# A change to a kernel

A Trainium2 kernel in raw Bass. Each change is traced through the code before it is run; then its result is given, and at the end why.

## The inputs

From the reference program:

~~~python
kernel_name = 'mk_gnn_preln_d1_gnn_r8_0f360e'
_drawn_inputs = setup_inputs
def setup_inputs(seed: int=0):
    np.random.seed(seed)
    _w = jnp.asarray
    def _rec_inputs():
        import jax
        import jax.numpy as jnp
        _gk = jax.random.key(seed)
        x = -0.0009044 + 1 * jax.random.normal(jax.random.fold_in(_gk, 1), (12500, 16), jnp.float32)
        src = jax.random.randint(jax.random.fold_in(_gk, 2), (400000,), 0, 12500, jnp.int32)
        dst = jnp.minimum((12500 * jax.random.uniform(jax.random.fold_in(_gk, 3), (400000,)) ** 2.0).astype(jnp.int32), 99999)
        _o = jnp.argsort(dst, stable=True)
        src = src[_o]
        dst = dst[_o]
        edge_attr_64 = -2.32664e-05 + 0.999985 * jax.random.normal(jax.random.fold_in(_gk, 12), (400000, 64), jnp.float32)
        edge_weight1 = jax.random.uniform(jax.random.fold_in(_gk, 13), (400000, 1), jnp.float32, 0.0, 1)
        return (x, src, dst, edge_attr_64, edge_weight1)
    x, src, dst, edge_attr_64, edge_weight1 = _rec_inputs()
    def _L0_gnn_setup():
        import jax, jax.numpy as jnp
        import numpy as np
        N_NODES = 12500
        N_EDGES = 800000
        H = 16
        RF_DIM = 64
        key = jax.random.key(seed)
        ks = jax.random.split(key, 7)
        feat = jax.random.normal(ks[0], (N_NODES, H), dtype=jnp.float32)
        review_feat = jax.random.normal(ks[1], (N_EDGES, RF_DIM), dtype=jnp.float32)
        edge_w = jax.random.uniform(ks[2], (N_EDGES, 1), dtype=jnp.float32)
        src_idx = jax.random.randint(ks[3], (N_EDGES,), 0, N_NODES, dtype=jnp.int32)
        dst_idx = jax.random.randint(ks[4], (N_EDGES,), 0, N_NODES, dtype=jnp.int32)
        b1 = float(np.sqrt(6.0 / (H + H)))
        W_node = jax.random.uniform(ks[5], (H, H), minval=-b1, maxval=b1, dtype=jnp.float32)
        b2 = float(np.sqrt(6.0 / (H + RF_DIM)))
        W_review = jax.random.uniform(ks[6], (H, RF_DIM), minval=-b2, maxval=b2, dtype=jnp.float32)
        return {'feat': feat, 'review_feat': review_feat, 'edge_w': edge_w, 'src_idx': src_idx, 'dst_idx': dst_idx, 'W_node': W_node, 'W_review': W_review}
    _L0_gnn_all = _L0_gnn_setup()
    _L0_gnn_in = {k: v for k, v in _L0_gnn_all.items() if k in ('W_node', 'W_review')}
    del _L0_gnn_all
    return {'x': x, 'src': src, 'dst': dst, 'edge_attr_64': edge_attr_64, 'edge_weight1': edge_weight1, 'L0_gnn_W_node': _L0_gnn_in['W_node'], 'L0_gnn_W_review': _L0_gnn_in['W_review']}
def setup_inputs(seed=0):
    import zlib
    import numpy as np
    out = dict(_drawn_inputs(seed))
    spreads = {}
    factors = {}
    for name, (base, spread) in spreads.items():
        noise = np.random.default_rng([zlib.crc32(name.encode()), seed]).standard_normal(out[name].shape)
        drawn = base * np.exp(spread * noise) if base else spread * noise
        out[name] = jnp.asarray(drawn.astype(out[name].dtype))
    for name, factor in factors.items():
        out[name] = (out[name] * factor).astype(out[name].dtype)
    return out
~~~

## The kernel

This version passes the check below. Parts that the changes do not touch are left out, as marked.

~~~python
from contextlib import ExitStack
import concourse.bass as bass
from concourse import mybir
ALU = mybir.AluOpType
ACT = mybir.ActivationFunctionType
AX = mybir.AxisListType
F32 = mybir.dt.float32
I32 = mybir.dt.int32
F16 = mybir.dt.float16
U8 = mybir.dt.uint8
P = 128
J = 5
GROUP = J * P
WINDOW = 64
EPS = 1e-5
BANK = 512
LISTS = 125
CHUNK = 25 * P
GATHERED = 10
SORTED = 15
GROUPS = LISTS // J
CHUNKS = 98
NA = 4
LOW = NA * P
STEPS = 16
RANKS = P // STEPS
WIDTH = (4, 6, 7, 7, 7, 8, 8, 8, 8, 8, 8, 8, 7, 7, 6, 5)
BACK = (12.0, 10.0, 12.0, 13.0, 12.0, 14.5, 15.0, 15.5, 16.25, 17.5, 17.0, 16.5, 15.0, 16.0, 14.0, 13.0)
WIDEST = 8
COPIES = [sum(w > WIDEST // 2 for w in WIDTH[:x]) for x in range(STEPS + 1)]
FOLD = WIDEST // 2
SHIFT = 2 * NA
ROUNDS_SRC = 12
def start_of(j):
    x = j // RANKS
    return int(min(max((49 * (2 * j + 1)) / 128 - BACK[x], 0) // 1, CHUNKS - NA * WIDTH[x]))
START = [start_of(j) for j in range(P)]
BLOCKS = STEPS // 2
COLS = 2 * RANKS
HOT = COLS * LISTS + 4
SCALE = 8192.0
ROUNDER = float(3 << 22)
RS = 5
RP = 8
RH = 4
SUMS = [[]] + [list(range(25 * (x - 1) // 15, 25 * x // 15)) for x in range(1, STEPS)]
REST = GATHERED * GROUPS - SORTED * STEPS
PER_PHASE = STEPS + GROUPS
def step_of(g):
    return [y for y in range(STEPS) if g in SUMS[y]][0]
def place_p(x, last):
    return min(x, REST if last else x) + sum(len(SUMS[y]) for y in range(x))
def place_s(g, last):
    x = step_of(g)
    return min(x + 1, REST if last else x + 1) + g
def bass_gnn_preln(
# ... lines 57 to 60 left out
    edge_attr: bass.AP,
    edge_weight: bass.AP,
    w_node: bass.AP,
    w_review: bass.AP,
    out: bass.AP,
):
    N, H = x.shape
    E, R = edge_attr.shape
    F = R + H
    FS = R + 2 * H
    C = LISTS
    NP = N // C
    TILES = E // P
    NG = TILES // J
    NQ = GATHERED * GROUPS
    NSG = SORTED * GROUPS
    QT = GATHERED * LISTS
    NPAD = CHUNKS * P
    assert E == C * CHUNK and TILES == (GATHERED + SORTED) * LISTS and N == C * NP
    assert N <= NPAD <= N + WINDOW and REST > 0
    h_ext = nc.dram_tensor("h_ext", (2 * NPAD, H), F32, kind="Internal").ap()
    low_dram = nc.dram_tensor("low_dram", (1, SORTED * P * LISTS + 4), F16, kind="Internal").ap()
    base_dram = nc.dram_tensor("base_dram", (2, NG), F32, kind="Internal").ap()
    BLOCK = 32
    QB = NPAD // (4 * BLOCK)
    ROUNDS = 7
    RB = QB // ROUNDS
    LAST = (N - 3 * QB * BLOCK) // BLOCK
    REST_ROWS = N - (3 * QB + LAST) * BLOCK
    assert QB == ROUNDS * RB and 0 < REST_ROWS and QB - RB < LAST < QB
    def by_blocks(dram, sbuf, low, high):
        for q in range(4):
            end = high if q < 3 else min(high, LAST)
            first = q * QB
            yield (dram[(first + low) * BLOCK:(first + end) * BLOCK, :].rearrange("(k p) f -> p k f", p=BLOCK),
                   sbuf[q * BLOCK:(q + 1) * BLOCK, low:end, :])
        if high == QB:
            yield (dram[N - REST_ROWS:N, :], sbuf[3 * BLOCK:3 * BLOCK + REST_ROWS, LAST, :])
    with ExitStack() as ctx:
        def sb(name, shape, dt=F32):
            return ctx.enter_context(nc.sbuf_tensor(name, shape, dt))
        def sem(name):
            return ctx.enter_context(nc.semaphore(name))
        acc_raw = sb("acc", [P, N + WINDOW])
        acc = acc_raw[0:FS, :]
        base_row = acc_raw[FS:FS + 1, 0:NG].bitcast(I32)
        rel_t = sb("rel_t", [P, TILES])
        wgt_t = sb("wgt_t", [P, TILES])
        idx_t = sb("idx_t", [P, QT], I32)
        pos_t = sb("pos_t", [P, SORTED, GROUPS, J + 1], F16)
        digit0 = sb("digit0", [C, SORTED, P], F16)
        digit_now = sb("digit_now", [C, SORTED, P], F16)
        table = sb("table", [P, 2, CHUNKS, H], F16)
        ident = sb("ident", [P, P])
        mask = sb("mask", [C, WIDEST, P], U8)
        low_all = sb("low_all", [P, 2, HOT], F16)
        big = sb("big", [P, 2 * NA * HOT // 2 + P * H])
        masked = sb("masked", [C, RANKS, FOLD, H])
        hot = big[:, 0:NA * HOT].bitcast(F16).rearrange("p (k a n) -> p k a n", k=2, a=NA)
        found_h = big[0:C, NA * HOT:NA * HOT + P * H].rearrange("p (j f) -> p j f", f=H)
        src_f = big[0:C, 0:CHUNK]
# ... lines 122 to 128 left out
        out_sb = big[:, at + QB * H:at + 2 * QB * H].rearrange("p (k f) -> p k f", f=H)
        turned_back = big[:, NA * HOT:NA * HOT + 2 * RB * BLOCK].rearrange("p (i k f) -> p i k f", i=2, f=BLOCK)
        assert at + 2 * QB * H <= NA * HOT
        key_a = src_f[:, GATHERED * P:].rearrange("p (u j) -> p u j", j=P)
        by_rank_raw = sb("by_rank", [P, LISTS * H])
        by_rank = by_rank_raw[:].bitcast(F16).rearrange("p (i f l) -> p i f l", i=2, f=H)
        key_b = by_rank_raw[0:C, 0:SORTED * P].rearrange("p (u j) -> p u j", j=P)
        node = wgt_f[:, 0:SORTED * P].rearrange("p (u j) -> p u j", j=P)
        temp = dst_f[:, 0:SORTED * P].rearrange("p (u j) -> p u j", j=P)
        low_sb = by_rank_raw[:, 0:SORTED * LISTS // 2 + 1].bitcast(F16)[:, 0:SORTED * LISTS].rearrange("p (u l) -> p u l", l=LISTS)
        mid = sb("mid", [P, RS * J * (FS + WINDOW + WINDOW // 2)])
        vals_s = mid[:, 0:RS * J * FS].rearrange("p (s j f) -> p s j f", s=RS, f=FS)
        sel_s = mid[:, RS * J * FS:RS * J * (FS + WINDOW)].rearrange("p (s j w) -> p s j w", s=RS, w=WINDOW)
        hit_s = mid[:, RS * J * (FS + WINDOW):].bitcast(F16).rearrange("p (s j w) -> p s j w", s=RS, w=WINDOW)
        x_sb = mid[0:C, 0:NP * H].rearrange("p (i f) -> p i f", f=H)
        xc = mid[0:C, NP * H:2 * NP * H].rearrange("p (i f) -> p i f", f=H)
        sq = mid[0:C, 2 * NP * H:3 * NP * H].rearrange("p (i f) -> p i f", f=H)
        vals_p = sb("vals_p", [P, RP, J, F])
        sel_p = sb("sel_p", [P, RH, J, WINDOW])
        hit_p = sb("hit_p", [P, RH, J, WINDOW], F16)
        perm_raw = sb("perm", [P, RS * P * (J + 1) // 2])
        perm = perm_raw[:].bitcast(F16).rearrange("p (s e q) -> p s e q", s=RS, q=J + 1)
        h_rows = perm_raw[:, 0:CHUNKS * H]
        iota_i = sel_p[:, 0, 0:2, :].rearrange("p j w -> p (j w)").bitcast(I32)
        back_row = sel_p[:, 0, 2:4, :].rearrange("p j w -> p (j w)")
        start_row = sel_p[:, 3, 0:2, :].rearrange("p j w -> p (j w)")
        stat = sel_p[0:C, 1:3].rearrange("p s j w -> p (s j w)")[:, 0:4 * NP].rearrange("p (k i) -> p k i", k=4)
        iota = sb("iota", [P, P])
        edge_no = sb("edge_no", [P, P, J + 1], F16)
        own_i = sb("own_i", [P, NA], I32)
        own = sb("own", [P, NA])
        digit = sb("digit", [P, WIDEST], F16)
        width_row = sb("width_row", [P, P])
        top_row = sb("top_row", [P, P])
        zeros = sb("zeros", [P, H])
        ones = sb("ones", [P, P])
        w_rows = sb("w_rows", [H, FS])
        w_cols = sb("w_cols", [FS, BLOCK])
        span = sb("span", [C, 3, J])
        span_row = low_all[0:1].rearrange("p k n -> p (k n)").bitcast(F32)[:, 0:2 * NG].rearrange("p (k g) -> p k g", k=2)
        reach = sb("reach", [1, 4])
        reach_i = sb("reach_i", [1, 1], I32)
        over = sb("over", [P, 2])
        turn = sb("turn", [P, 8])
        turn_i = sb("turn_i", [1, 1], I32)
        count_p = sb("count_p", [P, 1])
        count_s = sb("count_s", [P, 1])
        h_only = sb("h_only", [P, 1])
        found = [ctx.enter_context(nc.psum_tensor(f"found{i}", [P, 2 * BANK], F32)) for i in range(2)]
        seg = [ctx.enter_context(nc.psum_tensor(f"seg{i}", [P, BANK], F32)) for i in range(2)]
        edge_h = [ctx.enter_context(nc.psum_tensor(f"edge_h{i}", [P, BANK], F32)) for i in range(2)]
        HP = J * 2 * H
        turn_bank = [found[0][:, 0:BANK], found[0][:, BANK:2 * BANK], found[1][:, 0:BANK], found[1][:, BANK:2 * BANK]]
# ... lines 182 to 186 left out
        w_in = sem("w_in")
# ... lines 188 to 205 left out
        turned = sem("turned")
        placed = sem("placed")
        low_stored = sem("low_stored")
        w_scaled = sem("w_scaled")
        w_placed = sem("w_placed")
        pass_open = sem("pass_open")
        begun_sp, begun_pool, begun_act, begun_dve, begun_pe = [sem(f"begun_{e}") for e in ("sp", "pool", "act", "dve", "pe")]
        next_step = sem("next_step")
        NEXT = 20
# ... lines 215 to 220 left out
        masked_low = sem("masked_low")
        masked_in = sem("masked_in")
        folded = sem("folded")
        chosen = sem("chosen")
        ranks_turned = sem("ranks_turned")
        rank_top = sem("rank_top")
        rank_in = sem("rank_in")
        perm_in = sem("perm_in")
        unsorted = sem("unsorted")
        h_placed = sem("h_placed")
        ea_s = [sem(f"ea_s{s}") for s in range(RS)]
        ea_p = [sem(f"ea_p{s}") for s in range(RP)]
        h_in = [sem(f"h_in{s}") for s in range(RP)]
        hit_s_in = sem("hit_s_in")
        hit_p_in = sem("hit_p_in")
        sel_s_in = sem("sel_s_in")
        sel_p_in = sem("sel_p_in")
        summed_s = sem("summed_s")
        summed_p = sem("summed_p")
        acc_step = sem("acc_step")
        over_found = sem("over_found")
        over_all = sem("over_all")
# ... lines 243 to 249 left out
        PARTS = 4
# ... lines 251 to 253 left out
        FIRST_REL = len(idx_parts)
        FIRST_WGT = FIRST_REL + len(tile_parts)
        FIRST_W = FIRST_WGT + len(tile_parts)
        FIRST_POS = FIRST_W + 1
        FIRST_LOW = FIRST_POS + len(rank_parts)
        TURNS = FIRST_LOW + len(rank_parts)
        HALF_F = H // 2
        def groups_ahead(x):
            return SUMS[x + 2] if x + 2 < STEPS else SUMS[x + 2 - STEPS]
        def groups_unsorted(x):
            return SUMS[x + 1] if x + 1 < STEPS else []
        def seg_p(x):
            return seg[x % 2][0:F, 0:WINDOW]
        def seg_s(g):
            x = step_of(g)
            n = 1 + g - SUMS[x][0]
            return seg[x % 2][0:FS, n * WINDOW:(n + 1) * WINDOW]
        def edge_of(g):
            x = step_of(g)
            n = g - SUMS[x][0]
            return edge_h[(x + 1) % 2][:, n * HP:(n + 1) * HP]
        def passes_on(eng):
            eng.wait_ge(reach_done, 1)
            return eng.value_load(reach_i[0:1, 0:1], min_val=1, max_val=ROUNDS_SRC * (N // WINDOW + 1))
        @block.sync
        def _(sp):
            sp.dma_start(x_sb, x.rearrange("(p i) f -> p i f", p=C)).then_inc(x_in, 16)
            sp.dma_start(src_i.rearrange("p (u e) -> p u e", e=P), src.rearrange("(u p e) -> p u e", p=C, e=P)).then_inc(src_in, 16)
            sp.dma_start(dst_i, dst.rearrange("(c e) -> c e", c=C)).then_inc(dst_in, 16)
            sp.dma_start(wgt_f, edge_weight.rearrange("(c e) o -> c (e o)", c=C)).then_inc(wgt_in, 16)
            sp.dma_start(w_rows[:, 0:R], w_review).then_inc(w_in, 16)
            sp.dma_start(w_rows[:, R:F], w_node).then_inc(w_in, 16)
            sp.dma_start(w_rows[:, F:FS], w_node).then_inc(w_in, 16)
            sp.wait_ge(zeros_made, 1)
            for i in range(2):
                sp.dma_start(h_ext[i * NPAD + N:(i + 1) * NPAD, :], zeros[0:NPAD - N, :]).then_inc(h_second, 16)
            sp.dma_start(low_dram[:, SORTED * P * LISTS:], zeros[0:1, 0:2].bitcast(F16)).then_inc(low_stored, 16)
            sp.wait_ge(h_done, 1)
            sp.dma_start(h_ext[0:N, :].rearrange("(p i) f -> p i f", p=C), xc).then_inc(h_stored, 16)
            sp.dma_start(h_ext[NPAD:NPAD + N, :].rearrange("(p i) f -> p i f", p=C), xc).then_inc(h_second, 16)
            sp.wait_ge(span_done, 1)
            sp.dma_start(base_dram.rearrange("k (c s) -> c k s", c=C), span[:, 0:2, :]).then_inc(span_out, 16)
# ... lines 296 to 300 left out
            def load_low(u, b, slot):
                nc.sync.dma_start(low_all[:, slot, :], low_dram[:, bass.ds(u * (P * LISTS) + b * (COLS * LISTS), HOT)].to_broadcast([P, HOT])
                             ).then_inc(low_in[slot], 16)
            def load_s(u, g):
                rows = edge_attr[bass.ds((u + GATHERED) * (LISTS * P) + g * GROUP, GROUP), :]
                sp.dma_start(vals_s[:, g % RS, :, 0:R], rows.rearrange("(j e) f -> e j f", j=J)).then_inc(ea_s[g % RS], 16)
            def load_p(q, slot):
                rows = edge_attr[bass.ds(q * GROUP, GROUP), :]
                sp.dma_start(vals_p[:, slot, :, 0:R], rows.rearrange("(j e) f -> e j f", j=J)).then_inc(ea_p[slot], 16)
            end = sp.alloc_register("end_sp")
            sp.reg_mov(end, 1 << 20)
            with sp.Fori(0, end) as ps:
# ... lines 313 to 321 left out
                def low_ahead(u, x, next_u):
                    b = x // 2
                    sp.wait_ge(hot_in, ps * (SORTED * BLOCKS) + u * BLOCKS + b + 2)
                    sp.sem_inc(begun_sp, 1)
                    if b + 3 < BLOCKS:
                        load_low(u, b + 3, (b + 1) % 2)
                    else:
                        load_low(next_u, b + 3 - BLOCKS, (b + 1) % 2)
                def sums_p(q, x):
                    sp.wait_ge(summed_p, ps * NQ + q + 1)
                    sp.sem_inc(begun_sp, 1)
                    load_p(q + RP, x % RP)
                def sums_s(u, g):
                    sp.wait_ge(summed_s, ps * NSG + u * GROUPS + g + 1)
                    sp.sem_inc(begun_sp, 1)
                    if g + RS < GROUPS:
                        load_s(u, g + RS)
                    else:
                        load_s(u + 1, g + RS - GROUPS)
# ... lines 341 to 378 left out
        def _(pool):
            nc.gpsimd.memset(ident[:], 0.0).then_inc(ident_zero, 1)
            nc.gpsimd.memset(h_only[:], 1.0).then_inc(ident_zero, 1)
            pool.wait_ge(ident_zero, 2)
# ... lines 383 to 398 left out
            nc.gpsimd.memset(pos_t[:], 0.0).then_inc(made, 1)
            nc.gpsimd.memset(acc, 0.0).then_inc(acc_step, 1)
            pool.wait_ge(h_stored, 16)
            pool.wait_ge(placed, FIRST_REL)
            end = pool.alloc_register("end_pool")
            pool.reg_mov(end, 1 << 20)
# ... lines 405 to 420 left out
        def _(act):
            act.wait_ge(src_in, 16)
            nc.scalar.copy(src_f, src_i).then_inc(src_float, 1)
            act.wait_ge(var_done, 1)
            nc.scalar.activation(stat[:, 2, :], stat[:, 1, :], ACT.Sqrt, scale=1.0 / (SCALE * SCALE)).then_inc(std_done, 1)
            def place(n, dest, blocks):
                act.wait_ge(turned, n + 1)
                nc.scalar.copy(dest, turn_bank[n % 4][:, 0:blocks * C].rearrange("p (k c) -> p k c", c=C)).then_inc(placed, 1)
            act.wait_ge(made, 1)
            by_list = idx_t[:].rearrange("p (k c) -> p k c", c=C)
            for i, (k, m) in enumerate(idx_parts):
                place(i, by_list[:, k:k + m, :], m)
            rel_by_chunk = rel_t[:].rearrange("p (c k) -> p k c", c=C)
            for i, (k, m) in enumerate(tile_parts):
                place(FIRST_REL + i, rel_by_chunk[:, k:k + m, :], m)
            wgt_by_chunk = wgt_t[:].rearrange("p (c k) -> p k c", c=C)
            for i, (k, m) in enumerate(tile_parts):
                place(FIRST_WGT + i, wgt_by_chunk[:, k:k + m, :], m)
            act.wait_ge(turned, FIRST_W + 1)
            nc.scalar.copy(w_cols[:, 0:H], turn_bank[FIRST_W % 4][0:FS, 0:H]).then_inc(placed, 1)
            for i, (k, m) in enumerate(rank_parts):
                n = FIRST_POS + i
                act.wait_ge(turned, n + 1)
                nc.scalar.copy(pos_t[:, k:k + m, :, 0:J],
                               turn_bank[n % 4][:, 0:m * C].rearrange("p (k g q) -> p k g q", g=GROUPS, q=J)).then_inc(placed, 1)
            for i, (k, m) in enumerate(rank_parts):
                place(FIRST_LOW + i, low_sb[:, k:k + m, :], m)
            act.wait_ge(placed, TURNS)
            nc.scalar.dma_start(low_dram[0:1, 0:SORTED * P * LISTS].rearrange("o (u j l) -> (o j) u l", u=SORTED, l=LISTS), low_sb
                                ).then_inc(low_stored, 16)
# ... lines 451 to 461 left out
            with act.Fori(0, end) as ps:
                def weigh(sel, hit, tile):
                    for j in range(J):
                        last = nc.scalar.activation(sel[:, j, :], hit[:, j, :], ACT.Copy, scale=wgt_t[:, bass.ds(tile + j, 1)])
                    return last
                def sel_of_p(q, x):
                    act.wait_ge(hit_p_in, ps * NQ + q + 1)
                    weigh(sel_p[:, x % RH], hit_p[:, x % RH], q * J).then_inc(sel_p_in, 1)
                def sel_of_s(u, g):
                    act.wait_ge(hit_s_in, ps * NSG + u * GROUPS + g + 1)
                    weigh(sel_s[:, g % RS], hit_s[:, g % RS], u * LISTS + (QT + g * J)).then_inc(sel_s_in, 1)
                def place_h(u, g):
                    act.wait_ge(unsorted, ps * NSG + u * GROUPS + SUMS[step_of(g)][-1] + 1)
                    nc.scalar.copy(vals_s[:, g % RS, :, R:FS],
                                   edge_of(g).rearrange("p (q f) -> p q f", f=2 * H)).then_inc(h_placed, 1)
                def round_ranks(u):
                    for i in range(2):
                        act.wait_ge(ranks_turned, ps * (2 * SORTED) + u * 2 + i + 1)
                        nc.scalar.copy(by_rank[:, 0, i * HALF_F:(i + 1) * HALF_F, :],
                                       found[i][:].rearrange("p (f l) -> p f l", l=P)[:, :, 0:C]).then_inc(rank_top, 1)
                act.wait_ge(pass_open, ps + 1)
                act.wait_ge(h_back, ps * 16 + 16)
                nc.scalar.copy(table[:, 0].rearrange("p k f -> p (k f)"), h_rows).then_inc(top_done, 1)
                sel_of_p(0, 0)
                sel_of_p(1, 1)
# ... lines 487 to 512 left out
        def _(dve):
            steps = [0]
            def link(ins):
                steps[0] += 1
                ins.then_inc(chain, 1)
                dve.wait_ge(chain, steps[0])
# ... lines 519 to 524 left out
            link(nc.vector.tensor_reduce(stat[:, 0, :], sq, AX.X, ALU.add))
            nc.vector.tensor_scalar(stat[:, 1, :], stat[:, 0, :], 1.0 / H, EPS, ALU.mult, ALU.add).then_inc(var_done, 1)
            dve.wait_ge(std_done, 1)
            link(nc.vector.reciprocal(stat[:, 3, :], stat[:, 2, :]))
            nc.vector.scalar_tensor_tensor(out=xc, in0=xc, scalar=0.0,
                                           in1=stat[:, 3, :].unsqueeze(2).to_broadcast([C, NP, H]),
                                           op0=ALU.max, op1=ALU.mult).then_inc(h_done, 1)
            dve.wait_ge(dst_in, 16)
            link(nc.vector.tensor_scalar(dst_f, dst_i, float(N), None, ALU.min))
            by_group = dst_f.rearrange("c (s e) -> c s e", s=J)
            link(nc.vector.tensor_reduce(span[:, 0, :], by_group, AX.X, ALU.min))
            link(nc.vector.tensor_reduce(span[:, 2, :], by_group, AX.X, ALU.max))
            nc.vector.tensor_tensor(span[:, 1, :], span[:, 2, :], span[:, 0, :], ALU.subtract).then_inc(span_done, 1)
            nc.vector.tensor_tensor(by_group, by_group, span[:, 0, :].unsqueeze(2).to_broadcast([C, J, GROUP]),
                                    ALU.subtract).then_inc(rel_done, 1)
            dve.wait_ge(w_in, 48)
            nc.vector.tensor_scalar(w_rows[:, R:FS], w_rows[:, R:FS], 1.0 / SCALE, None, ALU.mult).then_inc(w_scaled, 1)
            dve.wait_ge(made, 1)
            dve.wait_ge(src_float, 1)
            link(nc.vector.tensor_copy(iota[:], iota_i))
            link(nc.vector.scalar_tensor_tensor(out=key_a, in0=key_a, scalar=float(P),
                                                in1=iota[0:C, :].unsqueeze(1).to_broadcast([C, SORTED, P]),
                                                op0=ALU.mult, op1=ALU.add))
            here, there = key_a, key_b
            width = 2
            while width <= P:
# ... lines 551 to 578 left out
            link(nc.vector.tensor_scalar(reach[:, 1:2], reach[:, 1:2], 1.0, None, ALU.add))
            dve.wait_ge(turned, FIRST_W)
            link(nc.vector.tensor_scalar(node, key_a, 1.0 / P, 0.5 / P - 0.5, ALU.mult, ALU.add))
            link(nc.vector.tensor_scalar(node, node, ROUNDER, None, ALU.add))
            link(nc.vector.tensor_scalar(node, node, ROUNDER, None, ALU.subtract))
            nc.vector.scalar_tensor_tensor(out=key_b, in0=node, scalar=float(-P), in1=key_a, op0=ALU.mult, op1=ALU.add).then_inc(pos_done, 1)
            dve.wait_ge(pos_done, 1)
            link(nc.vector.tensor_tensor(node, node, start_row[0:C, :].unsqueeze(1).to_broadcast([C, SORTED, P]), ALU.subtract))
# ... lines 587 to 590 left out
            link(nc.vector.tensor_scalar(temp, temp, ROUNDER, None, ALU.subtract))
            nc.vector.scalar_tensor_tensor(out=key_a, in0=temp, scalar=float(-LOW), in1=node, op0=ALU.mult, op1=ALU.add).then_inc(low_done, 1)
            nc.vector.tensor_copy(digit0[:], temp)
            link(nc.vector.tensor_copy(digit_now[:], temp))
            nc.vector.tensor_copy(own[:], own_i[:])
            nc.vector.tensor_copy(digit[:], iota[:, 0:WIDEST])
            link(nc.vector.tensor_copy(edge_no[:], iota[:].unsqueeze(2).to_broadcast([P, P, J + 1])))
            dve.wait_ge(placed, TURNS)
            def hot_column(k, a):
                return nc.vector.tensor_scalar(hot[:, k, a, :], low_all[:, k, :], own[:, a:a + 1], None, ALU.is_equal)
# ... lines 601 to 606 left out
            with dve.Fori(0, end) as ps:
                def make_hot(u, x):
                    b = x // 2 + 1
                    if x % 2 == 0:
                        ahead = ps * (SORTED * BLOCKS // 2 * 16) + u * (BLOCKS // 2 * 16) + (b // 2 * 16 + 16)
                        dve.wait_ge(low_in[b % 2], ahead)
                        hot_column(b % 2, 0)
                        hot_column(b % 2, 1)
                    else:
                        hot_column(b % 2, 2)
                        hot_column(b % 2, 3).then_inc(hot_in, 1)
                def mark(u):
                    nc.vector.tensor_tensor(mask[:], digit_now[:, bass.ds(u, 1), :].rearrange("p o j -> p (o j)").unsqueeze(1).to_broadcast([C, WIDEST, P]),
                                            digit[0:C, :].unsqueeze(2).to_broadcast([C, WIDEST, P]), ALU.is_equal).then_inc(mask_in, 1)
                def masks_of(x, low, high):
                    return mask[:, low:high, x * RANKS:(x + 1) * RANKS].rearrange("p b j -> p j b").unsqueeze(3).to_broadcast([C, RANKS, high - low, H])
                def rows_of(x, low, high):
                    return found[x % 2][0:C, :].rearrange("p (j b f) -> p j b f", j=RANKS, f=H)[:, :, low:high, :]
                def mask_low(u, x):
                    before = ps * (SORTED * STEPS) + u * STEPS + x
                    dve.wait_ge(found_in, before + 1)
                    if x == 0:
                        dve.wait_ge(mask_in, ps * SORTED + u + 1)
                    dve.wait_ge(chosen, before)
                    nc.vector.tensor_tensor(masked[:], rows_of(x, 0, FOLD), masks_of(x, 0, FOLD), ALU.mult).then_inc(masked_low, 1)
                def copy_high(u, x):
                    if WIDTH[x] == FOLD:
                        return
                    dve.wait_ge(masked_low, ps * (SORTED * STEPS) + u * STEPS + (x + 1))
                    dve.sem_inc(begun_dve, 1)
                    nc.vector.copy_predicated(masked[:, :, 0:WIDTH[x] - FOLD, :], masks_of(x, FOLD, WIDTH[x]), rows_of(x, FOLD, WIDTH[x])).then_inc(masked_in, 1)
                def fold_four(u, x):
                    if WIDTH[x] == FOLD:
                        dve.wait_ge(masked_low, ps * (SORTED * STEPS) + u * STEPS + (x + 1))
                    else:
                        dve.wait_ge(masked_in, ps * (SORTED * COPIES[STEPS]) + u * COPIES[STEPS] + COPIES[x + 1])
                    nc.vector.tensor_tensor(masked[:, :, 0:2, :], masked[:, :, 0:2, :], masked[:, :, 2:4, :], ALU.add).then_inc(folded, 1)
                def fold_two(u, x):
                    dve.wait_ge(folded, ps * (SORTED * STEPS) + u * STEPS + (x + 1))
                    nc.vector.tensor_tensor(found_h[:, x * RANKS:(x + 1) * RANKS, :], masked[:, :, 0, :], masked[:, :, 1, :], ALU.add).then_inc(chosen, 1)
                def find_hits(hit, tile):
                    return nc.vector.tensor_tensor(hit, iota[:, 0:WINDOW].unsqueeze(1).to_broadcast([P, J, WINDOW]),
                                                   rel_t[:, bass.ds(tile, J)].unsqueeze(2).to_broadcast([P, J, WINDOW]), ALU.is_equal)
                def hits_p(q, x):
                    find_hits(hit_p[:, x % RH], q * J).then_inc(hit_p_in, 1)
                def hits_s(u, g):
                    find_hits(hit_s[:, g % RS], u * LISTS + (QT + g * J)).then_inc(hit_s_in, 1)
                def make_perm(u, g):
                    nc.vector.tensor_tensor(perm[:, g % RS], edge_no[:],
                                            pos_t[:, bass.ds(u, 1), g, :].to_broadcast([P, P, J + 1]),
                                            ALU.is_equal).then_inc(perm_in, 1)
                def add_p(q, x, before):
                    base = dve.value_load(base_row[0:1, bass.ds(q, 1)], min_val=0, max_val=N)
                    dve.wait_ge(summed_p, ps * NQ + q + 1)
                    dve.wait_ge(acc_step, before)
                    window = acc[0:F, bass.ds(base, WINDOW)]
                    nc.vector.scalar_tensor_tensor(out=window, in0=seg_p(x),
                                                   scalar=count_p[0:F, 0:1], in1=window, op0=ALU.mult, op1=ALU.add).then_inc(acc_step, 1)
                def add_s(u, g, before):
                    base = dve.value_load(base_row[0:1, bass.ds(u * GROUPS + (NQ + g), 1)], min_val=0, max_val=N)
                    dve.wait_ge(summed_s, ps * NSG + u * GROUPS + SUMS[step_of(g)][-1] + 1)
                    dve.wait_ge(acc_step, before)
                    window = acc[:, bass.ds(base, WINDOW)]
                    nc.vector.scalar_tensor_tensor(out=window, in0=seg_s(g),
                                                   scalar=count_s[0:FS, 0:1], in1=window, op0=ALU.mult, op1=ALU.add).then_inc(acc_step, 1)
                def split_ranks(u):
                    for i in range(2):
                        dve.wait_ge(ranks_turned, ps * (2 * SORTED) + u * 2 + i + 1)
                        dve.wait_ge(rank_top, ps * (2 * SORTED) + u * 2 + i + 1)
                        fs = slice(i * HALF_F, (i + 1) * HALF_F)
                        nc.vector.tensor_tensor(by_rank[:, 1, fs, :],
                                                found[i][:].rearrange("p (f l) -> p f l", l=P)[:, :, 0:C],
                                                by_rank[:, 0, fs, :], ALU.subtract).then_inc(rank_in, 1)
                dve.wait_ge(top_done, ps + 1)
                nc.vector.tensor_tensor(table[:, 1].rearrange("p k f -> p (k f)"), h_rows,
                                        table[:, 0].rearrange("p k f -> p (k f)"), ALU.subtract).then_inc(table_done, 1)
                added = ps * NG + 1
                hits_p(0, 0)
                hits_p(1, 1)
# ... lines 686 to 708 left out
                with dve.Fori(0, SORTED - 1) as t:
                    added_t = dve.snap(ps * NG + t * PER_PHASE + (STEPS + 1))
                    u = t + 1
                    def add_of_p(x):
                        if SUMS[x]:
                            dve.wait_ge(summed_s, ps * NSG + t * GROUPS + SUMS[x][-1] + 1)
                            dve.sem_inc(begun_dve, 1)
                        add_p((t + 1) * STEPS + x, x, added_t + place_p(x, False))
                    def add_of_s(x, n):
                        if n < len(SUMS[x]):
                            add_s(t, SUMS[x][n], added_t + place_s(SUMS[x][n], False))
                    mark(u)
                    for step in range(STEPS):
                        if step:
                            mask_low(u, step - 1)
                            copy_high(u, step - 1)
                        make_hot(u, step)
                        if step:
                            fold_four(u, step - 1)
                        if step:
                            add_of_p(step - 1)
                            fold_two(u, step - 1)
                        for g in groups_unsorted((step + 1) % STEPS):
                            make_perm(t if step + 1 < STEPS else t + 1, g)
                        if step:
                            add_of_s(step - 1, 0)
                        hits_p((t + 1) * STEPS + (step + 2), step + 2)
# ... lines 736 to 746 left out
                    split_ranks(u)
                added = ps * NG + (STEPS + 1 + (SORTED - 1) * PER_PHASE)
                u = SORTED - 1
                nxt = [1]
                def after(ins):
                    nxt[0] += 1
                    ins.then_inc(next_step, 1)
                    dve.wait_ge(next_step, ps * NEXT + nxt[0])
                    dve.sem_inc(begun_dve, 1)
                for step in range(STEPS + 1):
                    if step:
                        if SUMS[step - 1]:
                            dve.wait_ge(summed_s, ps * NSG + u * GROUPS + SUMS[step - 1][-1] + 1)
                            dve.sem_inc(begun_dve, 1)
                        if step - 1 < REST:
                            add_p(SORTED * STEPS + step - 1, step - 1, added + place_p(step - 1, True))
                        for g in SUMS[step - 1]:
                            add_s(u, g, added + place_s(g, True))
                    if step + 1 < STEPS:
                        for g in groups_unsorted(step + 1):
# ... lines 767 to 777 left out
                    if step == 4:
# ... lines 779 to 789 left out
                        after(nc.vector.tensor_scalar(turn[:, 4:5], turn[:, 0:1], -2.0, None, ALU.mult))
                        after(nc.vector.tensor_scalar(turn[:, 5:6], turn[:, 6:7], -2000.0, -2.0, ALU.mult, ALU.add))
                        after(nc.vector.tensor_scalar(top_row[:], width_row[:], turn[:, 5:6], None, ALU.add))
                        after(nc.vector.tensor_scalar(digit_now[:], digit0[:], turn[0:C, 4:5], None, ALU.add))
                        after(nc.vector.tensor_tensor(beyond, digit_now[:], top_row[0:C, :].unsqueeze(1).to_broadcast([C, SORTED, P]), ALU.is_lt))
                        after(nc.vector.scalar_tensor_tensor(out=digit_now[:], in0=beyond, scalar=100.0, in1=digit_now[:], op0=ALU.mult, op1=ALU.add))
                    if step == STEPS - 2:
                        dve.wait_ge(hit_s_in, ps * NSG + NSG)
                        dve.wait_ge(hit_p_in, ps * NQ + NQ)
                        after(nc.vector.tensor_scalar(rel_t[:], rel_t[:], turn[:, 3:4], None, ALU.subtract))
                dve.wait_ge(acc_step, ps * NG + NG + 1)
                after(nc.vector.tensor_copy(count_p[:], turn[:, 6:7]))
                after(nc.vector.tensor_tensor(count_s[:], turn[:, 6:7], h_only[:], ALU.max))
                after(nc.vector.tensor_scalar(base_row, base_row, turn[FS:FS + 1, 3:4], float(N), ALU.add, ALU.min))
                assert nxt[0] == NEXT, nxt
                dve.wait_ge(x_again, ps * (16 * 5) + 16 * 5)
                dve.sem_inc(pass_open, 1)
                dve.wait_ge(reach_done, ps + 1)
                dve.sem_inc(begun_dve, 1)
                dve.reg_load(end, reach_i[0:1, 0:1])
            for r in range(ROUNDS):
                dve.wait_ge(product, r + 1)
                back = turned_back[:, r % 2]
                if r >= 2:
                    dve.wait_ge(out_done, r - 1)
                nc.vector.transpose(back.rearrange("p k f -> p (k f)"), result[r][:, 0:RB * BLOCK]).then_inc(back_done, 1)
                dve.wait_ge(back_done, r + 1)
                blocks = slice(r * RB, (r + 1) * RB)
# ... lines 818 to 820 left out
        def _(pe):
            pe.wait_ge(ident_done, 1)
            turns = [0]
            def turn_blocks(tiles):
                n = turns[0]
                turns[0] += 1
                if n >= 4:
                    pe.wait_ge(placed, n - 3)
                for q, tile in enumerate(tiles):
                    last = nc.tensor.transpose(turn_bank[n % 4][:, q * C:(q + 1) * C], tile, ident[0:C, 0:C])
                last.then_inc(turned, 1)
            pe.wait_ge(src_float, 1)
            for k, m in idx_parts:
                turn_blocks([src_f[:, (k + q) * P:(k + q + 1) * P] for q in range(m)])
            pe.wait_ge(rel_done, 1)
            for k, m in tile_parts:
                turn_blocks([dst_f[:, (k + q) * P:(k + q + 1) * P] for q in range(m)])
            pe.wait_ge(wgt_in, 16)
            for k, m in tile_parts:
                turn_blocks([wgt_f[:, (k + q) * P:(k + q + 1) * P] for q in range(m)])
            pe.wait_ge(w_scaled, 1)
            pe.wait_ge(placed, FIRST_W - 3)
            nc.tensor.transpose(turn_bank[FIRST_W % 4][0:FS, 0:H], w_rows[:], ident[0:H, 0:H]).then_inc(turned, 1)
            turns[0] += 1
            pe.wait_ge(pos_done, 1)
            for k, m in rank_parts:
                turn_blocks([key_b[:, k + q, :] for q in range(m)])
            pe.wait_ge(low_done, 1)
            for k, m in rank_parts:
                turn_blocks([key_a[:, k + q, :] for q in range(m)])
            pe.wait_ge(placed, TURNS)
            end = pe.alloc_register("end_pe")
            pe.reg_mov(end, 1 << 20)
            with pe.Fori(0, end) as ps:
# ... lines 855 to 872 left out
                def turn_ranks(u):
                    for i in range(2):
                        pe.wait_ge(chosen, ps * (SORTED * STEPS) + u * STEPS + STEPS)
                        for f in range(HALF_F):
                            last = nc.tensor.transpose(found[i][:, f * P:f * P + C], found_h[:, :, i * HALF_F + f], ident[0:C, 0:C])
                        last.then_inc(ranks_turned, 1)
                def unsort(u, g):
                    pe.wait_ge(perm_in, ps * NSG + u * GROUPS + g + 1)
                    for q in range(J):
                        last = nc.tensor.matmul(edge_of(g)[:, q * 2 * H:(q + 1) * 2 * H], perm[:, g % RS, :, q],
                                                by_rank[:, :, :, g * J + q].rearrange("p i f -> p (i f)"), start=True, stop=True)
                    last.then_inc(unsorted, 1)
                def sum_p(q, turn_of_slot, x):
                    pe.wait_ge(sel_p_in, ps * NQ + q + 1)
                    slot = x % RP
                    in_pass = -(-(NQ - slot) // RP)
                    pe.wait_ge(ea_p[slot], ps * (in_pass * 16) + turn_of_slot * 16 + 16)
                    pe.wait_ge(h_in[slot], ps * (in_pass * J * 16) + turn_of_slot * (J * 16) + J * 16)
                    for j in range(J):
                        last = nc.tensor.matmul(seg_p(x), vals_p[:, slot, j, :], sel_p[:, x % RH, j, :],
                                                start=(j == 0), stop=(j == J - 1))
                    last.then_inc(summed_p, 1)
                def sum_s(u, g):
                    pe.wait_ge(sel_s_in, ps * NSG + u * GROUPS + g + 1)
                    pe.wait_ge(ea_s[g % RS], ps * (NSG // RS * 16) + u * (GROUPS // RS * 16) + (g // RS * 16 + 16))
                    pe.wait_ge(h_placed, ps * NSG + u * GROUPS + g + 1)
                    for j in range(J):
                        last = nc.tensor.matmul(seg_s(g), vals_s[:, g % RS, j, :], sel_s[:, g % RS, j, :],
                                                start=(j == 0), stop=(j == J - 1))
                    last.then_inc(summed_s, 1)
                def bank_free(before, x, last):
                    if x >= 2:
                        added = (place_s(SUMS[x - 2][-1], last) if SUMS[x - 2] else place_p(x - 2, last)) + 1
                        pe.wait_ge(acc_step, before + added)
                pe.wait_ge(pass_open, ps + 1)
                pe.wait_ge(table_done, ps + 1)
                for step in range(STEPS):
                    look_up(0, step)
                    if step >= 2:
                        pe.wait_ge(acc_step, ps * NG + (1 + step - 1))
                    sum_p(step, step // RP, step)
                turn_ranks(0)
# ... lines 915 to 930 left out
                for step in range(STEPS):
# ... lines 932 to 938 left out
                    if step == 2:
                        pe.wait_ge(over_found, ps + 1)
                        nc.tensor.matmul(found[0][:, 0:1], ones[0:C, :], over[0:C, 0:1], start=True, stop=True).then_inc(over_all, 1)
                pe.wait_ge(reach_done, ps + 1)
                pe.sem_inc(begun_pe, 1)
                pe.reg_load(end, reach_i[0:1, 0:1])
            loops = passes_on(pe)
            pe.wait_ge(acc_step, loops * NG + 1)
            for r in range(ROUNDS):
                for q in range(4):
# ... lines 949 to 953 left out
_INS = ["x", "src", "dst", "edge_attr_64", "edge_weight1", "L0_gnn_W_node", "L0_gnn_W_review"]
_OUTS = [((12500, 16), "float32")]
def kernel(**inputs):
# ... lines 957 to 962 left out
    for name in _INS:
        a = _np.ascontiguousarray(inputs[name])
        arrays[f"in_{name}_dram"] = a
        args.append(nc.dram_tensor(f"in_{name}_dram", a.shape, _mybir.dt.from_np(a.dtype), kind="ExternalInput").ap())
    for i, (shape, dtype) in enumerate(_OUTS):
        dt = _mybir.dt.from_np(_np.dtype(dtype))
        args.append(nc.dram_tensor(f"out_{i}_dram", shape, dt, kind="ExternalOutput").ap())
# ... lines 970 to 974 left out
~~~

## The check

Each version is built for the chip and then run in the instruction-level simulator with its race detector on. The run must end, and the outputs must be finite and agree with the reference within bounds. A version can fail by a data race, a semaphore race, a deadlock, NaN or inf, wrong values, a read of memory that it has not written, or a refusal by the build. The simulator fills memory that was never written with NaN and refuses most reads of bytes that still belong to an earlier tile.

## Change 1, to the kernel above

~~~diff
--- before.py
+++ after.py
@@ -67,7 +67,6 @@
     N, H = x.shape
     E, R = edge_attr.shape
     F = R + H
-    FS = R + 2 * H
     C = LISTS
     NP = N // C
     TILES = E // P
@@ -101,9 +100,10 @@
             return ctx.enter_context(nc.sbuf_tensor(name, shape, dt))
         def sem(name):
             return ctx.enter_context(nc.semaphore(name))
+        ROW_PART = 96
         acc_raw = sb("acc", [P, N + WINDOW])
-        acc = acc_raw[0:FS, :]
-        base_row = acc_raw[FS:FS + 1, 0:NG].bitcast(I32)
+        acc = acc_raw[0:F, :]
+        base_row = acc_raw[ROW_PART:ROW_PART + 1, 0:NG].bitcast(I32)
         rel_t = sb("rel_t", [P, TILES])
         wgt_t = sb("wgt_t", [P, TILES])
         idx_t = sb("idx_t", [P, QT], I32)
@@ -136,13 +136,13 @@
         node = wgt_f[:, 0:SORTED * P].rearrange("p (u j) -> p u j", j=P)
         temp = dst_f[:, 0:SORTED * P].rearrange("p (u j) -> p u j", j=P)
         low_sb = by_rank_raw[:, 0:SORTED * LISTS // 2 + 1].bitcast(F16)[:, 0:SORTED * LISTS].rearrange("p (u l) -> p u l", l=LISTS)
-        mid = sb("mid", [P, RS * J * (FS + WINDOW + WINDOW // 2)])
-        vals_s = mid[:, 0:RS * J * FS].rearrange("p (s j f) -> p s j f", s=RS, f=FS)
-        sel_s = mid[:, RS * J * FS:RS * J * (FS + WINDOW)].rearrange("p (s j w) -> p s j w", s=RS, w=WINDOW)
-        hit_s = mid[:, RS * J * (FS + WINDOW):].bitcast(F16).rearrange("p (s j w) -> p s j w", s=RS, w=WINDOW)
+        mid = sb("mid", [P, RS * J * (F + WINDOW + WINDOW // 2)])
+        vals_s = mid[:, 0:RS * J * F].rearrange("p (s j f) -> p s j f", s=RS, f=F)
+        sel_s = mid[:, RS * J * F:RS * J * (F + WINDOW)].rearrange("p (s j w) -> p s j w", s=RS, w=WINDOW)
+        hit_s = mid[:, RS * J * (F + WINDOW):].bitcast(F16).rearrange("p (s j w) -> p s j w", s=RS, w=WINDOW)
         x_sb = mid[0:C, 0:NP * H].rearrange("p (i f) -> p i f", f=H)
         xc = mid[0:C, NP * H:2 * NP * H].rearrange("p (i f) -> p i f", f=H)
-        sq = mid[0:C, 2 * NP * H:3 * NP * H].rearrange("p (i f) -> p i f", f=H)
+        sq = by_rank_raw[0:C, 0:NP * H].rearrange("p (i f) -> p i f", f=H)
         vals_p = sb("vals_p", [P, RP, J, F])
         sel_p = sb("sel_p", [P, RH, J, WINDOW])
         hit_p = sb("hit_p", [P, RH, J, WINDOW], F16)
@@ -162,8 +162,8 @@
         top_row = sb("top_row", [P, P])
         zeros = sb("zeros", [P, H])
         ones = sb("ones", [P, P])
-        w_rows = sb("w_rows", [H, FS])
-        w_cols = sb("w_cols", [FS, BLOCK])
+        w_rows = sb("w_rows", [H, F])
+        w_cols = sb("w_cols", [F, BLOCK])
         span = sb("span", [C, 3, J])
         span_row = low_all[0:1].rearrange("p k n -> p (k n)").bitcast(F32)[:, 0:2 * NG].rearrange("p (k g) -> p k g", k=2)
         reach = sb("reach", [1, 4])
@@ -227,6 +227,7 @@
         rank_in = sem("rank_in")
         perm_in = sem("perm_in")
         unsorted = sem("unsorted")
+        top_placed = sem("top_placed")
         h_placed = sem("h_placed")
         ea_s = [sem(f"ea_s{s}") for s in range(RS)]
         ea_p = [sem(f"ea_p{s}") for s in range(RP)]
@@ -267,7 +268,7 @@
         def seg_s(g):
             x = step_of(g)
             n = 1 + g - SUMS[x][0]
-            return seg[x % 2][0:FS, n * WINDOW:(n + 1) * WINDOW]
+            return seg[x % 2][0:F, n * WINDOW:(n + 1) * WINDOW]
         def edge_of(g):
             x = step_of(g)
             n = g - SUMS[x][0]
@@ -283,7 +284,6 @@
             sp.dma_start(wgt_f, edge_weight.rearrange("(c e) o -> c (e o)", c=C)).then_inc(wgt_in, 16)
             sp.dma_start(w_rows[:, 0:R], w_review).then_inc(w_in, 16)
             sp.dma_start(w_rows[:, R:F], w_node).then_inc(w_in, 16)
-            sp.dma_start(w_rows[:, F:FS], w_node).then_inc(w_in, 16)
             sp.wait_ge(zeros_made, 1)
             for i in range(2):
                 sp.dma_start(h_ext[i * NPAD + N:(i + 1) * NPAD, :], zeros[0:NPAD - N, :]).then_inc(h_second, 16)
@@ -437,7 +437,7 @@
             for i, (k, m) in enumerate(tile_parts):
                 place(FIRST_WGT + i, wgt_by_chunk[:, k:k + m, :], m)
             act.wait_ge(turned, FIRST_W + 1)
-            nc.scalar.copy(w_cols[:, 0:H], turn_bank[FIRST_W % 4][0:FS, 0:H]).then_inc(placed, 1)
+            nc.scalar.copy(w_cols[:, 0:H], turn_bank[FIRST_W % 4][0:F, 0:H]).then_inc(placed, 1)
             for i, (k, m) in enumerate(rank_parts):
                 n = FIRST_POS + i
                 act.wait_ge(turned, n + 1)
@@ -472,8 +472,8 @@
                     weigh(sel_s[:, g % RS], hit_s[:, g % RS], u * LISTS + (QT + g * J)).then_inc(sel_s_in, 1)
                 def place_h(u, g):
                     act.wait_ge(unsorted, ps * NSG + u * GROUPS + SUMS[step_of(g)][-1] + 1)
-                    nc.scalar.copy(vals_s[:, g % RS, :, R:FS],
-                                   edge_of(g).rearrange("p (q f) -> p q f", f=2 * H)).then_inc(h_placed, 1)
+                    nc.scalar.copy(vals_s[:, g % RS, :, R:F],
+                                   edge_of(g).rearrange("p (q i f) -> p q i f", i=2, f=H)[:, :, 0, :]).then_inc(top_placed, 1)
                 def round_ranks(u):
                     for i in range(2):
                         act.wait_ge(ranks_turned, ps * (2 * SORTED) + u * 2 + i + 1)
@@ -537,8 +537,8 @@
             nc.vector.tensor_tensor(span[:, 1, :], span[:, 2, :], span[:, 0, :], ALU.subtract).then_inc(span_done, 1)
             nc.vector.tensor_tensor(by_group, by_group, span[:, 0, :].unsqueeze(2).to_broadcast([C, J, GROUP]),
                                     ALU.subtract).then_inc(rel_done, 1)
-            dve.wait_ge(w_in, 48)
-            nc.vector.tensor_scalar(w_rows[:, R:FS], w_rows[:, R:FS], 1.0 / SCALE, None, ALU.mult).then_inc(w_scaled, 1)
+            dve.wait_ge(w_in, 32)
+            nc.vector.tensor_scalar(w_rows[:, R:F], w_rows[:, R:F], 1.0 / SCALE, None, ALU.mult).then_inc(w_scaled, 1)
             dve.wait_ge(made, 1)
             dve.wait_ge(src_float, 1)
             link(nc.vector.tensor_copy(iota[:], iota_i))
@@ -668,7 +668,11 @@
                     dve.wait_ge(acc_step, before)
                     window = acc[:, bass.ds(base, WINDOW)]
                     nc.vector.scalar_tensor_tensor(out=window, in0=seg_s(g),
-                                                   scalar=count_s[0:FS, 0:1], in1=window, op0=ALU.mult, op1=ALU.add).then_inc(acc_step, 1)
+                                                   scalar=count_s[0:F, 0:1], in1=window, op0=ALU.mult, op1=ALU.add).then_inc(acc_step, 1)
+                def add_low(u, g):
+                    dve.wait_ge(top_placed, ps * NSG + u * GROUPS + SUMS[step_of(g)][-1] + 1)
+                    parts = edge_of(g).rearrange("p (q i f) -> p q i f", i=2, f=H)
+                    nc.vector.tensor_tensor(vals_s[:, g % RS, :, R:F], parts[:, :, 1, :], vals_s[:, g % RS, :, R:F], ALU.add).then_inc(h_placed, 1)
                 def split_ranks(u):
                     for i in range(2):
                         dve.wait_ge(ranks_turned, ps * (2 * SORTED) + u * 2 + i + 1)
@@ -723,6 +727,8 @@
                             mask_low(u, step - 1)
                             copy_high(u, step - 1)
                         make_hot(u, step)
+                        for g in SUMS[step]:
+                            add_low(t, g)
                         if step:
                             fold_four(u, step - 1)
                         if step:
@@ -754,6 +760,9 @@
                     dve.wait_ge(next_step, ps * NEXT + nxt[0])
                     dve.sem_inc(begun_dve, 1)
                 for step in range(STEPS + 1):
+                    if step < STEPS:
+                        for g in SUMS[step]:
+                            add_low(u, g)
                     if step:
                         if SUMS[step - 1]:
                             dve.wait_ge(summed_s, ps * NSG + u * GROUPS + SUMS[step - 1][-1] + 1)
@@ -800,7 +809,7 @@
                 dve.wait_ge(acc_step, ps * NG + NG + 1)
                 after(nc.vector.tensor_copy(count_p[:], turn[:, 6:7]))
                 after(nc.vector.tensor_tensor(count_s[:], turn[:, 6:7], h_only[:], ALU.max))
-                after(nc.vector.tensor_scalar(base_row, base_row, turn[FS:FS + 1, 3:4], float(N), ALU.add, ALU.min))
+                after(nc.vector.tensor_scalar(base_row, base_row, turn[ROW_PART:ROW_PART + 1, 3:4], float(N), ALU.add, ALU.min))
                 assert nxt[0] == NEXT, nxt
                 dve.wait_ge(x_again, ps * (16 * 5) + 16 * 5)
                 dve.sem_inc(pass_open, 1)
@@ -840,7 +849,7 @@
                 turn_blocks([wgt_f[:, (k + q) * P:(k + q + 1) * P] for q in range(m)])
             pe.wait_ge(w_scaled, 1)
             pe.wait_ge(placed, FIRST_W - 3)
-            nc.tensor.transpose(turn_bank[FIRST_W % 4][0:FS, 0:H], w_rows[:], ident[0:H, 0:H]).then_inc(turned, 1)
+            nc.tensor.transpose(turn_bank[FIRST_W % 4][0:F, 0:H], w_rows[:], ident[0:H, 0:H]).then_inc(turned, 1)
             turns[0] += 1
             pe.wait_ge(pos_done, 1)
             for k, m in rank_parts:
~~~

### Trace

1. The hunks, in order.
 - `FS` goes. `ROW_PART = 96`; `acc` covers partitions 0:80, and `base_row` names partition 96.
 - `mid` shrinks; `vals_s` slots hold F = 80 columns, `sel_s` and `hit_s` shift, and `sq` moves to `by_rank_raw`.
 - `w_rows` and `w_cols` shrink to F.
 - New semaphore `top_placed`.
 - `seg_s` has F rows.
 - The third `w_rows` DMA goes.
 - The `w_cols` copy reads 0:F.
 - `place_h` copies only part 0 and increments `top_placed`.
 - `w_in` wait 48 becomes 32; scaling covers R:F.
 - `add_s` uses `count_s[0:F]`; new DVE `add_low` increments `h_placed`.
 - `add_low` is called in the `t` loop and in the last phase.
 - The `turn` row becomes ROW_PART; the PE weight transpose writes 0:F.

2. Sizes. R = 64, H = 16, F = 80, old FS = 96. `ROW_PART` equals old FS, so `base_row` stays on the same partition, and `turn[96:97]` starts there too. The memset of `acc` now stops at partition 80; partitions 80 to 95 have no printed reader. No printed line still says `FS`. `mid` is 25*(80+96) = 4400 columns: `vals_s` 0:2000, `sel_s` 2000:3600, `hit_s` 3600:4400. SBUF use falls.

3. Does the new overlay inside `mid` clash with setup data? `x_sb` is 0:1600 and `xc` 1600:3200, inside 4400. `xc` is read by the SP DMAs into `h_ext`. It overlaps `vals_s` slot 4 (1600:2000) and `sel_s` slots 0 to 3 (2000:3280). Formerly it overlapped `vals_s` slots 3 and 4 and `sel_s` slots 0 to 2. The earliest `sel_s` write is slot 0 in both layouts, and the first overlapped `vals_s` load is later than before. The exact SP wait for `h_second` is in left-out lines; the change does not move a conflicting first write earlier there. Pool awaits `h_stored`, which also follows `xc`.

4. Is `sq` safe in `by_rank_raw`? Its row has LISTS*H = 2000 fp32, and `sq` needs 100*16 = 1600 on 125 partitions. `link(nc.vector.tensor_reduce(stat[:, 0, :], sq, ...))` makes DVE wait for that reader through `chain`. The sort on DVE writes `key_b` afterwards, and ACT writes `low_sb` only after later turns. The overlay has its ordering.

5. Weights. Two DMAs now increment `w_in` by 16 each, total 32, and DVE waits for 32, so both have completed. The transpose of `w_rows` [16, 80] gives [80, 16], read as `[0:F, 0:H]`. One copy of `w_node` must serve one h per edge. Formerly the top and low halves occupied 32 rows with two weight copies; now they are added first and use one. In exact arithmetic this is the same sum. The two halves are f16 values held in fp32 PSUM, and their sum lands in fp32 `vals_s`, so no low part is rounded to f16.

6. `add_low` operands. `edge_of(g)` is [P, 160], viewed [P, 5, 2, 16]; part 1 is [P, 5, 16], as is `vals_s[:, g % RS, :, 64:80]`. One input is PSUM and one SBUF; the Trainium skill allows a VectorE instruction one PSUM tensor input. All operands are fp32 on 128 partitions starting at 0. In-place output equals the second input element for element.

7. Does ACT's copy reach DVE before the addition? `add_low` waits for `top_placed` at `u*25 + SUMS[x][-1] + 1`, which ACT alone increments. For x = 1, SUMS[1] = [0], value 1 at u = 0; for x = 3, SUMS[3] = [3, 4], value 5; for x = 15, SUMS[15] = [23, 24], value 25. This waits for the last copy of the step, so ACT has also finished reading that bank before DVE starts. A same-bank ACT/DVE collision is the danger the Trainium skill describes for PSUM; waiting for the whole step removes it for this bank. SUMS[x+1] uses the other `edge_h` bank.

8. Can PE overwrite the bank while DVE reads it? The bank of SUMS[x] is next used by SUMS[x+2]. `sum_s` waits `h_placed >= ps*NSG + u*GROUPS + g + 1`, and that count now comes from DVE in group order, 25 per u. After PE has passed `sum_s` for all of SUMS[x], all those reads are done. At the phase edge SUMS[15] uses bank (15+1)%2 = 0 and SUMS[1] uses bank 0 as well; the next SUMS[1] also needs the later ranks. The PE call order in the phases is in left-out lines, but `groups_unsorted` and the DVE order put unsort of SUMS[x+2] one step behind the sums of SUMS[x].

9. Slot reuse in `vals_s`: five slots, g+5 after g. ACT's write waits `unsorted` for the later group. PE issues that unsort after `sum_s(g)`, several steps back, and PE finishes matmuls in program order. That sum itself waited for `add_low(g)`. The DMA writes columns 0:64 only, disjoint from 64:80.

10. Could the new DVE wait close a cycle? In the `t` loop at step x, DVE has issued `make_hot`, then waits for SUMS[x]. Their `make_perm` ran at step x-2: SUMS[3] was made at step 1. SUMS[1] for the next t is made at step 15; the first ones are in left-out lines. PE unsorts SUMS[x] in step x-1, whose sums need `h_placed` from DVE step x-1 and `acc_step` for step x-3, all earlier. ACT must copy SUMS[x] before any ACT wait on DVE work issued after `add_low`, such as `hits_p` for x+2. The ACT loop order is left out, so this cannot be settled there.

11. The last phase: at step 1, `add_low(14, 0)` precedes the wait on step 0 sums; at step 15 groups 23 and 24; step 16 has none, guarded by `step < STEPS`. SUMS[15] perms come at step 13. `add_s(g)` for step x runs at step x+1, after its `add_low`. Total `h_placed` is 15*25 = 375 = NSG per pass, matching PE's `ps * NSG`.

12. `count_s[0:F]` keeps the rows R:F of `h_only`, whose row 64 boundary is unchanged. `seg_s` uses at most columns 64:192 of its bank, unaffected.

13. Weighing. Data ordering, shapes, legality and arithmetic close on printed lines. The riskiest access is DVE's new read of `edge_h`, closed by the `top_placed` wait before it and the `h_placed` wait in `sum_s` after it. The residual risk is a deadlock from ACT's unprinted order. The forecast is a pass.

Verdict before the run: it passes the check (chance of passing: 79 in 100).

### Result

The version passed the check. It also gave the right result on a Trainium2 chip.

## Why change 1 passed

A near version failed with a data race:

~~~text
PsumBankConflict: PSUM bank conflict (core 0): DVE READ(edge_h1) and the earlier Activation READ(edge_h1) both use PSUM bank 7, partitions 0-31, and nothing orders them: the earlier instruction is Activation instruction #163 and engine DVE is only synchronized with Activation instructions through #162.
Prior Instruction I-6329 : ACT TensorCopy wait:S[unsorted]>=R[Activation_tmp_6166] out=[dt.float32@mid_set+864:[[4400, 128], [80, 5], [1, 16]]] in=[dt.float32@edge_h1_set+160:[[512, 128], [32, 5], [1, 16]]]  update:S[top_placed]++1
[cut]
~~~

From that version to this one:

~~~diff
--- before.py
+++ after.py
@@ -671,5 +671,5 @@
                                                    scalar=count_s[0:F, 0:1], in1=window, op0=ALU.mult, op1=ALU.add).then_inc(acc_step, 1)
                 def add_low(u, g):
-                    dve.wait_ge(top_placed, ps * NSG + u * GROUPS + g + 1)
+                    dve.wait_ge(top_placed, ps * NSG + u * GROUPS + SUMS[step_of(g)][-1] + 1)
                     parts = edge_of(g).rearrange("p (q i f) -> p q i f", i=2, f=H)
                     nc.vector.tensor_tensor(vals_s[:, g % RS, :, R:F], parts[:, :, 1, :], vals_s[:, g % RS, :, R:F], ALU.add).then_inc(h_placed, 1)
~~~

The place most likely to break is the new DVE read of `edge_h`. `edge_of(g)` puts all groups of one step in one PSUM bank, and ACT reads that bank in `place_h`. The line that holds is `dve.wait_ge(top_placed, ps * NSG + u * GROUPS + SUMS[step_of(g)][-1] + 1)`: DVE starts only after ACT has copied the step's last group.

The near version waited for `g + 1`. Its message shows ACT instruction I-6329 reading `edge_h1_set+160` and writing `mid_set+864`. Since HP = 160 and a slot is 400 columns, that is n = 1, slot 2 (864 = 2*400 + 64), which fits g = 2 in SUMS[2] = [1, 2]. The DVE instruction is not printed; likely it is `add_low` for g = 1, whose wait for 2 covers ACT only through #162 while #163 is this copy. This version waits for 3.

The message states the rule: ACT and DVE reads sharing PSUM bank 7 and partitions 0-31 must be ordered. The PSUM page agrees that two engines on one bank and quadrant collide, reads against reads included. The near version on a chip: not run. Before the change only ACT read `edge_h` in the printed lines, so this pair did not exist.

The trace in hindsight. The forecast was right, and step 7 decided it: it named the ACT/DVE same-bank collision and the whole-step wait that prevents it. Its counts hold: 1, 5 and 25.

Step 13 is false in "Data ordering, shapes, legality and arithmetic close on printed lines": step 8 leans on PE's call order and step 3 on SP's wait for `h_second`, both left out. Step 9 also relies on PE's issue order ("several steps back") without saying that it is left out, step 10 asserts PE's unsort step the same way, and step 12 relies on the left-out setup of `h_only`.

The pass settles, for this run, step 10's doubt about a deadlock from ACT's order, and the chip result agrees.

To carry over. When a second engine begins to read PSUM data that another engine also reads, check that its wait covers the other engine's last access to the whole bank, not only to its own group's columns.
